# A change to a kernel

A Trainium2 kernel in raw Bass. Each change is traced through the code before it is run; then its result is given, and at the end why.

## The inputs

The reference program's inputs, by name, type and shape:

~~~text
x: float32 [2, 512, 1024]
ctx_4096: float32 [2, 1024, 1024]
L0_attn_attn_qkvw: float32 [1024, 3072]
L0_attn_attn_qkvb: float32 [3072]
L0_attn_attn_ow: float32 [1024, 1024]
L0_attn_attn_ob: float32 [1024]
L0_xattn_x1_scale: float32 [1]
L0_xattn_x1_zp: float32 [1]
L0_xattn_x2_scale: float32 [1]
L0_xattn_x2_zp: float32 [1]
L0_ffn_W_base: float32 [1024, 1024]
L0_ffn_b_base: float32 [1024]
L0_ffn_W_router: float32 [8, 1024]
L0_ffn_A: float32 [8, 16, 1024]
L0_ffn_B: float32 [8, 1024, 16]
~~~

## The kernel

This version passes the check below. Parts that the changes do not touch are left out, as marked.

~~~python
import concourse.bass as bass
from concourse import mybir
from concourse.alu_op_type import AluOpType as ALU
from contextlib import ExitStack
def decoder_layer(nc, xT, x, wqkv, qkvb, ow, ob, ctx_in, scales, wbT, bb, art, bt, out):
    f32, f32r, bf16, f16, u32 = mybir.dt.float32, mybir.dt.float32r, mybir.dt.bfloat16, mybir.dt.float16, mybir.dt.uint32
    ACT = mybir.ActivationFunctionType
    AX = mybir.AxisListType.X
    P = 128
    H = x.shape[1]
    TOK = x.shape[0]
    NB = ctx_in.shape[0]
    S = TOK // NB
    KT = H // P
    HD = 32
    HPG = P // HD
    G = H // P
    QT = S // P
    NS = HPG * QT
    UNITS = G * NB
    SM_SCALE = float(HD) ** -0.5
    NE = 8
    ER = art.shape[2] - NE
# ... lines 24 to 33 left out
    with es:
# ... lines 35 to 38 left out
        big_hi = at("big_hi", 0, [P, NB, KT, S], f32r)
        big_lo = at("big_lo", 32, [P, NB, KT, S], f32r)
        big_raw = at("big_raw", 32, [P, NB, KT, S], f32)
        warm = at("warm", 140, [P, S], bf16)
        w_hi = at("w_hi", 64, [P, 3, KT, P], f32r)
        w_lo = at("w_lo", 76, [P, 3, KT, P], f32r)
        w_raw = at("w_raw", 88, [P, 3, KT, P], f32)
        q_hi = at("q_hi", 100, [P, S], f32r)
        q_lo = at("q_lo", 102, [P, S], f32r)
        k_hi = at("k_hi", 104, [P, S], f32r)
        k_lo = at("k_lo", 106, [P, S], f32r)
        qp = at("qp", 108, [P, 2, HPG, S], f32r)
        kp = at("kp", 124, [P, 2, HPG, S], f32r)
        probs = at("probs", 140, [P, HPG, QT, S], f32)
        v_nat = at("v_nat", 172, [P, 2, QT, P], f32)
        vT = at("vT", 176, [P, S], f32)
        l_col = at("l_col", 178, [P, 2, NS], f32)
        r_row = at("r_row", 178.25, [NS, P], f32)
        r_all = at("r_all", 186, [P, S], f32)
        ctxs = at("ctxs", 188, [P, S], f32)
# ... lines 59 to 62 left out
        c_raw = at("c_raw", 192, [P, H], f32)
        ob_sb = at("ob_sb", 200, [P, H], f32)
        c_q = at("c_q", 204, [P, H], bf16)
# ... lines 66 to 70 left out
        c_sum = at("c_sum", 182, [P, NB, H], f16)
# ... lines 72 to 77 left out
        c2 = at("c2", 64, [P, NB, KT, H], bf16)
# ... lines 79 to 83 left out
        quant = at("quant", 140, [P, H], f32)
        qtmp = at("qtmp", 132, [P, 2, H], f32)
        xres = at("xres", 124, [P, 2, H], f32)
        x1s = [at(f"x1s{q}", off, [P, H], f32) for q, off in enumerate((176, 172, 148, 152))]
        wb_raw = [at(f"wb_raw{h}", off, [P, KT, S], f32) for h, off in enumerate((156, 32))]
        wb_lo = [at(f"wb_lo{h}", off, [P, KT, S], f32r) for h, off in enumerate((156, 32))]
        wb_hi = [at(f"wb_hi{h}", off, [P, KT, S], f32r) for h, off in enumerate((64, 16))]
        corr = at("corr", 180, [P, NB, H], f32)
        c1 = at("c1", 188, [P, H], bf16)
        c1_sum = at("c1_sum", 191.75, [P, 2], f32)
        x2T = at("x2T", 0, [P, KT, P], f32)
        x2T_hi = [at(f"x2T_hi{q}", 4 + 4 * q, [P, KT, P], f32r) for q in range(2)]
        x2T_lo = [at(f"x2T_lo{q}", off, [P, KT, P], f32r) for q, off in enumerate((12, 104))]
        art_sb = at("art_sb", 108, [P, KT, ER + NE], f32)
        bt_hi = at("bt_hi", 100, [P, H], f32r)
        bt_lo = at("bt_lo", 144, [P, H], f32r)
        hw = at("hw", 120.5, [P, ER], f32)
        hwT_hi = at("hwT_hi", 121, [P, P], f32r)
        hwT_lo = at("hwT_lo", 121.5, [P, P], f32r)
        r3 = at("r3", 124, [P, 2, H], f32)
        bt_raw = at("bt_raw", 144, [P, H], f32)
        xb = at("xb", 180, [P, 2, H], f32)
        x2s = at("x2s", 192, [P, 2, H], f32)
        bb_sb = at("bb_sb", 200, [P, H], f32)
        banks = [es.enter_context(nc.psum_tensor(f"bank{i}", [P, 512], f32)) for i in range(8)]
# ... lines 109 to 114 stand in the diff
            return MAX[1] if isinstance(u, int) and u == UNITS - 2 else CTX
        out_banks = ((1, 7), (0, 2), (3, 4), (1, 7), (0, 2), (1, 7), (0, 2), (1, 7))
        sum_banks = ((5, 6), (0, 2))
        product_banks, c1_bank = (5, 6), 3
        base_banks, x2_banks, hidden_bank, hw_bank = ((0, 2), (1, 7)), (5, 6), 4, 3
        first_x2_banks = (0, 2)
        ctx_d = nc.dram_tensor("ctx_scratch", [H, TOK], f32).ap()
        c2_d = nc.dram_tensor("c2_scratch", [NB * KT, P, H], bf16).ap()
        x2_d = nc.dram_tensor("x2_scratch", [TOK, H], f32).ap()
        r_d = nc.dram_tensor("r_scratch", [NS, P], f32).ap()
        r_heads = r_d.rearrange("(j t) q -> j (t q)", t=QT)
        ow_v = ow.rearrange("(k p) n -> p k n", p=P)
        wb_v = wbT.rearrange("(k p) n -> p k n", p=P)
        ctx_v = ctx_d.rearrange("(k p) t -> p k t", p=P)
        ctx_tiles = ctx_in.rearrange("b (k p) n -> (b k) p n", p=P)
        names = """x_hi_ok x_lo_ok wq_hi wq_lo bias_in const_in w_in w_hi_ok w_split proj_done hi_ok lo_ok vT_ok vt_mm v_ok
        max_mm rowmax m_mm m_hi_ok m_ok shift_in st_mm exp_ok sum_ok pv_mm r_ok r_mm r_row_ok r_out r_in ctx_ok
        ctx_out const_ok idb_ok ctxq_in ctxq_1 ctxq_2 ctxq_ok c2_out ow_hi ow_lo wb_in const_w
        cs_mm corr_ok sc_ok
        cx_pool cx_hi_ok cx_lo_ok cx_split cx7_hi cx7_lo xr_ok a_half a_mm r1_half r1_ok st1 mv1 ve1 rstd1 nm1 x1_ok qp1 qp2 c1_ok tr_mm c1T_ok
        b_mm k1 kc_ok x1c_ok t_ok r2_ok st2 mv2 ve2 rstd2 nm2 x2_ok
        bt_in bt_hi_ok bt_ok art_in wb_hi wb_lo_even wb_lo_odd xt_mm xt_ok xthi_ok xtlo_ok h_mm rv1 rv2 rv3 re_ok
        rw1 weights comb_ok hw_ok hwt_mm hwthi_ok hwtlo_ok c_mm c_half xb_ok r3_ok st3 mv3 ve3 rstd3 nm3
        wv_hi o_ok o_first o_second r3_half passed plus_ok ctx_added scale_q w_scaled warm_ok""".split()
        sem = {n: es.enter_context(nc.semaphore(n)) for n in names}
        big_in = [[es.enter_context(nc.semaphore(f"big_in{b}_{k}")) for k in range(KT)] for b in range(NB)]
        c2_in = [es.enter_context(nc.semaphore(f"c2_in{b}")) for b in range(NB)]
        wv_in = es.enter_context(nc.semaphore("wv_in"))
        by_parity = {n: [es.enter_context(nc.semaphore(f"{n}_{q}")) for q in range(2)]
                     for n in ("a_in", "xr_in", "x2_in", "x2_out", "o_out")}
        packed = [es.enter_context(nc.semaphore(f"packed{j}")) for j in range(HPG)]
        block = es.enter_context(nc.Block())
        def steps_of(eng, step):
            step(0, 0, 0)
            step(1, 1, 0)
            step(2, 0, 1)
            step(3, 1, 1)
            with eng.Fori(2, G - 1) as g:
                step(2 * g, 0, g)
                step(2 * g + 1, 1, g)
            for s in range(UNITS - 2, UNITS + 2):
                step(s, s % 2, s // 2)
        def stages(s):
            if not isinstance(s, int):
# ... lines 159 to 162 left out
        def score_slot(n, second):
            return 6 + (34 * n + 14) // 15 if second else 2 + (38 * n + 14) // 15
        def transposed_slot(n, third):
            return 8 + (39 * n + 14) // 15 if third else 2 + 3 * n
        def raw_home(n):
            return n if n < 2 else 2 + n % 2
        def max_bank(s, n):
            return MAX[1 - n % 2] if isinstance(s, int) and s == UNITS else MAX[n % 3]
        def wait_alone(eng, semaphore, value):
            eng.wait_ge(semaphore, value)
            eng.sem_inc(sem["passed"], 1)
        def bank(i, lo=0, hi=512):
            return banks[i][:, lo:hi]
        @block.sync
        def _(sp):
            def load_x(b, k):
                sp.dma_start(big_raw[:, b, k], xT[k * P:(k + 1) * P, b * S:(b + 1) * S]).then_inc(big_in[b][k], 16)
# ... lines 180 to 187 stand in the diff
                load_x(1, k)
            for n in range(4):
                sp.dma_start(sc[:, n:n + 1], scales[n].rearrange("(a n) -> a n", a=1).to_broadcast([P, 1])).then_inc(sem["const_in"], 16)
            def pack(s, par, j, which):
                rows = slice(j * HD, (j + 1) * HD)
                if which == "q":
                    parts = ((qp, 0, q_hi), (qp, PACK_HI2, q_lo), (qp, PACK_LO, q_hi))
                else:
                    parts = ((kp, 0, k_hi), (kp, PACK_HI2, k_hi), (kp, PACK_LO, k_lo))
                if not isinstance(s, int) or s >= 2:
                    sp.wait_ge(sem["st_mm"], NS * (s - 2) + QT * (j + 1))
                for dst, row, src in parts:
                    sp.dma_start(dst[row:row + HD, par, j, :].bitcast(f32), src[rows, :].bitcast(f32)).then_inc(packed[j], 16)
            def load_ow(h, projected):
                sp.wait_ge(sem["proj_done"], projected)
                for k in range(0, KT, KT // 2):
                    sp.dma_start(big_raw[:, h, k:k + KT // 2], ow_v[:, k:k + KT // 2, h * S:(h + 1) * S]).then_inc(big_in[h][k], 16)
            def load_c2(b):
                sp.wait_ge(sem["c2_out"], 16 * KT * (b + 1))
# ... lines 207 to 214 left out
            def store_context(u, q, gu):
                wait_alone(sp, sem["ctx_ok"], u + 1)
                sp.dma_start(ctx_d[bass.ds(gu * P, P), q * S:(q + 1) * S], ctxs[:, :]).then_inc(sem["ctx_out"], 16)
# ... lines 218 to 222 left out
            def spread_recip(u):
# ... lines 224 to 226 left out
                for j in range(HPG):
                    sp.dma_start(r_all[j * HD:(j + 1) * HD, :], r_heads[j:j + 1, :].to_broadcast([HD, S])).then_inc(sem["r_in"], 16)
# ... lines 229 to 233 left out
            def step(s, par, g):
                proj, maxima, finish = stages(s)
                if proj:
                    if not isinstance(s, int) or s >= 1:
                        wait_alone(sp, sem["ctxq_ok"], s)
                    sp.dma_start(c_raw[:, :], ctx_tiles[bass.ds(s, 1)].rearrange("a p n -> (a p) n")).then_inc(sem["ctxq_in"], 16)
                begin = isinstance(s, int) and s == 0
                def load_w():
# ... lines 242 to 244 left out
                    sp.dma_start(w_raw[:].rearrange("p a k c -> p (a k c)"), wq_v[bass.ds(g + 1, 1)].rearrange("a p n -> (a p) n")).then_inc(sem["w_in"], 16)
# ... lines 246 to 256 left out
                if isinstance(s, int) and s == UNITS - 1:
                    sp.wait_ge(sem["w_split"], 3 * G - 1 + FIRST)
                    sp.wait_ge(sem["ctx_out"], 16 * (UNITS - 3))
# ... lines 260 to 266 left out
                    wait_alone(sp, sem["lo_ok"], 2 * s + 2)
                    if not begin:
                        pack(s, par, 0, "k")
                        pack(s, par, 1, "k")
                    if 2 not in early:
                        pack(s, par, 2, "q")
                if maxima:
                    store_shift(s, par)
                if isinstance(s, int) and s >= UNITS - 2:
                    load_ow(s + 2 - UNITS, 3 * s + 3)
                if proj:
                    pack(s, par, 2, "k")
                    if 3 not in early:
                        pack(s, par, 3, "q")
                    pack(s, par, 3, "k")
                    if begin:
                        load_w()
                if proj:
                    wait_alone(sp, sem["ctxq_ok"], s + 1)
                    sp.dma_start(c2_d[bass.ds(s, 1)].rearrange("a p n -> (a p) n"), c_q[:, :]).then_inc(sem["c2_out"], 16)
                if isinstance(s, int) and s == 1:
                    sp.dma_start(ob_sb[:, :], ob.rearrange("(a n) -> a n", a=1).to_broadcast([P, H])).then_inc(sem["const_w"], 16)
            step(0, 0, 0)
            step(1, 1, 0)
            step(2, 0, 1)
            step(3, 1, 1)
            with sp.Fori(2, G - 1) as g:
                step(2 * g, 0, g)
                step(2 * g + 1, 1, g)
            step(UNITS - 2, 0, G - 1)
            step(UNITS - 1, 1, G - 1)
            def load_residual(n):
                q = n % 2
                if n >= 2:
                    sp.wait_ge(sem["r1_ok"], n - 1)
                sp.dma_start(xres[:, q, :], x[n * P:(n + 1) * P, :]).then_inc(by_parity["xr_in"][q], 16)
            def store_x2(n):
                sp.wait_ge(sem["x2_ok"], n + 1)
                sp.dma_start(x2_d[n * P:(n + 1) * P, :], qtmp[:, n % 2, :]).then_inc(by_parity["x2_out"][n % 2], 16)
            def load_x2(n, par):
                if not isinstance(n, int) or n >= 2:
                    sp.wait_ge(sem["xb_ok"], n - 1)
                    wait_alone(sp, sem["xt_mm"], n - 1)
# ... lines 310 to 312 left out
            def store(n, par):
                wait_alone(sp, sem["o_ok"], n + 1)
# ... lines 315 to 332 left out
            sp.wait_ge(sem["ctx_out"], 16 * (UNITS - 1))
            load_tile(4)
            sp.wait_ge(sem["a_mm"], 2)
            load_c2(1)
            load_tile(5)
            load_residual(4)
            for k in range(KT):
                sp.dma_start(wb_raw[0][:, k], wbT[k * P:(k + 1) * P, 0:S]).then_inc(sem["wb_in"], 16)
            sp.dma_start(bt_raw[:, :], bt).then_inc(sem["bt_in"], 16)
            load_tile(6)
            load_residual(5)
            store_x2(0)
            load_tile(7)
            store_x2(1)
            load_x2(0, 0)
            load_residual(6)
            store_x2(2)
            load_x2(1, 1)
            load_residual(7)
            store_x2(3)
            sp.wait_ge(sem["xr_ok"], NT)
            sp.dma_start(bb_sb[:, :], bb.rearrange("(a n) -> a n", a=1).to_broadcast([P, H])).then_inc(sem["bt_in"], 16)
            sp.wait_ge(sem["a_mm"], NT - 1)
            sp.dma_start(art_sb[:, :, :], art).then_inc(sem["art_in"], 16)
            sp.wait_ge(sem["a_half"], NT)
            for k in range(0, KT, KT // 2):
                sp.dma_start(wb_raw[1][:, k:k + KT // 2], wb_v[:, k:k + KT // 2, S:2 * S]).then_inc(sem["wb_in"], 16)
            store_x2(4)
            store_x2(5)
            load_x2(2, 0)
            load_x2(3, 1)
            store(0, 0)
            store_x2(6)
            store(1, 1)
            store_x2(7)
            for q in range(2):
                sp.wait_ge(by_parity["x2_out"][q], 16 * NT // 2)
            with sp.Fori(2, NT // 2) as i:
                load_x2(2 * i, 0)
                store(2 * i - 2, 0)
                load_x2(2 * i + 1, 1)
                store(2 * i - 1, 1)
            store(NT - 2, 0)
            for done, cols in (("o_second", slice(LAST_ACT, H)), ("o_first", slice(0, LAST_ACT))):
                sp.wait_ge(sem[done], 1)
                sp.dma_start(out[(NB * S - P):NB * S, cols], r3[:, 1, cols]).then_inc(by_parity["o_out"][1], 16)
# ... lines 379 to 381 left out
        def _(pe):
# ... lines 383 to 388 left out
            def out_group(n, h, k):
# ... lines 390 to 409 left out
                if n == 0:
                    pe.wait_ge(sem["ow_lo"], h * KT + k + 1)
# ... lines 412 to 418 left out
            def step(s, par, g):
# ... lines 420 to 422 left out
                def transpose_v():
# ... lines 424 to 428 left out
                    if isinstance(s, int) and s == 1:
                        pe.wait_ge(sem["const_ok"], 1)
# ... lines 431 to 433 left out
                def project(n):
# ... lines 435 to 459 left out
                    mm = split_mm(dst, (w_hi[:, piece, k, :], w_lo[:, piece, k, :]),
# ... lines 461 to 488 left out
                def score_t(n):
                    j, t = n // QT, n % QT
                    if n == 0:
                        pe.wait_ge(sem["shift_in"], 32 * (s - 1))
                        if isinstance(s, int) and s == 2:
                            pe.wait_ge(sem["plus_ok"], 1)
# ... lines 495 to 544 left out
                if first:
                    pe.wait_ge(sem["warm_ok"], 1)
# ... lines 547 to 574 left out
            def column_sums(b):
                pe.wait_ge(sem["ctx_added"], UNITS // NB * (b + 1))
# ... lines 577 to 593 left out
            def context_product(m):
# ... lines 595 to 601 left out
                if m == NT - 1:
                    pe.wait_ge(sem["xt_ok"], 2)
                for h in range(2):
                    for k in range(KT):
                        mm = nc.tensor.matmul(bank(product_banks[h]), c1T[:, m % 2, k, :], c2[:, m // (NT // 2), k, h * 512:(h + 1) * 512],
                                              start=(k == 0), stop=(k == KT - 1))
                mm.then_inc(sem["b_mm"], 1)
            def transpose_x2(n, par, i):
                pe.wait_ge(by_parity["x2_in"][par], 16 * (i + 1))
                if isinstance(n, int) and n == 0:
                    pe.wait_ge(sem["r1_ok"], NT - 1)
                    into = first_x2_banks
                else:
                    pe.wait_ge(sem["xt_ok"], n)
                    into = x2_banks
                    if isinstance(n, int) and n <= 2:
                        pe.wait_ge(sem["t_ok"], NT - 2 + n)
                for k in range(KT):
                    mm = nc.tensor.transpose(bank(into[k // 4], (k % 4) * P, (k % 4 + 1) * P), x2s[:, par, k * P:(k + 1) * P], ident[:, :])
                mm.then_inc(sem["xt_mm"], 1)
            def hidden(n):
                pe.wait_ge(sem["xt_ok"], n + 1)
                if isinstance(n, int) and n == 0:
                    pe.wait_ge(sem["art_in"], 16)
                else:
                    pe.wait_ge(sem["hw_ok"], n)
                for k in range(KT):
                    mm = nc.tensor.matmul(banks[hidden_bank][:, 0:ER + NE], x2T[:, k, :], art_sb[:, k, :], start=(k == 0), stop=(k == KT - 1))
                mm.then_inc(sem["h_mm"], 1)
            def base(n, par, h):
                if h == 0:
                    pe.wait_ge(sem["xtlo_ok"], n + 1)
                    if not isinstance(n, int) or n >= 2:
                        pe.wait_ge(sem["r3_ok"], n - 1)
                    elif n == 1:
                        pe.wait_ge(sem["r1_ok"], NT)
                for k in range(KT):
                    if isinstance(n, int) and n == 0:
                        pe.wait_ge(sem["wb_lo_odd" if k % 2 else "wb_lo_even"], h * KT // 2 + k // 2 + 1)
                    split_mm(bank(base_banks[par][h]), (x2T_hi[par][:, k, :], x2T_lo[par][:, k, :]),
                             (wb_hi[h][:, k], wb_lo[h][:, k]), k, -1)
            def last_quarters(n, par):
                for q in range(2):
                    dst = banks[x2_banks[q]][:, 0:256]
                    cols = slice(q * 256, (q + 1) * 256)
                    bt_cols = slice(512 + q * 256, 768 + q * 256)
                    for k in range(KT):
                        if q == 0 and k == 4:
                            experts(n, par, (0,))
                        split_mm(dst, (x2T_hi[par][:, k, :], x2T_lo[par][:, k, :]),
                                 (wb_hi[1][:, k, cols], wb_lo[1][:, k, cols]), k, -1)
# ... lines 653 to 663 left out
            def experts(n, par, halves=(0, 1)):
                pe.wait_ge(sem["hwtlo_ok"], n + 1)
                if isinstance(n, int) and n == 0:
                    pe.wait_ge(sem["bt_ok"], 1)
# ... lines 668 to 712 left out
            for h in range(2):
                out_project(7, h)
            transpose_c1(6)
            transpose_x2(0, 0, 0)
            context_product(5)
            hidden(0)
            context_product(6)
            last_step(0, 0, 0, True)
            last_step(1, 1, 0, True)
            with pe.Fori(1, NT // 2 - 1) as i:
                last_step(2 * i, 0, i, True)
                last_step(2 * i + 1, 1, i, True)
            last_step(NT - 2, 0, NT // 2 - 1, True)
            last_step(NT - 1, 1, NT // 2 - 1, False)
        @block.scalar
        def _(act):
            def split_x(b, ks):
# ... lines 730 to 735 stand in the diff
            act.wait_ge(wv_in, 16)
            for half in (slice(0, KT // 2), slice(KT // 2, KT)):
                nc.scalar.activation(w_hi[:, 2, half].rearrange("p k c -> p (k c)"), w_raw[:, 2, half].rearrange("p k c -> p (k c)"), ACT.Identity).then_inc(sem["wv_hi"], 1)
            def step(s, par, g):
                proj, maxima, finish = stages(s)
                prev = not isinstance(s, int) or s >= 1
                def exp_scores(i):
                    j, t = i // QT, i % QT
                    act.wait_ge(sem["st_mm"], NS * (s - 2) + i + 1)
                    if i == 0 and (not isinstance(s, int) or s >= 3):
                        act.wait_ge(sem["pv_mm"], s - 2)
                    nc.scalar.activation(probs[:, j, t, :], bank(ST0 + i % 2), ACT.Exp).then_inc(sem["exp_ok"], 1)
                def exp_sum(n):
                    act.wait_ge(sem["rowmax"], NS * (s - 1) + n + 1)
                    nc.scalar.activation(bank(max_bank(s, n)), bank(max_bank(s, n)), ACT.Exp, bias=m_col[:, n:n + 1],
                                         accum_out=l_col[:, 1 - par, n:n + 1]).then_inc(sem["sum_ok"], 1)
                done, turned, third = 0, 0, isinstance(s, int) and s == 2
# ... lines 753 to 769 left out
                if proj:
                    act.wait_ge(sem["proj_done"], 3 * s + 3)
                    if not prev:
                        act.wait_ge(sem["scale_q"], 1)
# ... lines 774 to 793 left out
            def normalise_x1(n):
                act.wait_ge(sem["nm1"], n + 1)
                nc.scalar.activation(x1s[n % 4][:, :], x1s[n % 4][:, :], ACT.Identity, scale=mv[:, 3 * (n % 2), 2:3], bias=mv[:, 3 * (n % 2), 3:4]).then_inc(sem["x1_ok"], 1)
# ... lines 797 to 801 left out
                nc.scalar.activation(quant[:, :], x1s[n % 4][:, :], ACT.Relu, scale=sc[:, 4:5], bias=sc[:, 1:2]).then_inc(sem["qp1"], 1)
            def centre_c1(n):
                act.wait_ge(sem["qp2"], n + 1)
                if n == 0:
                    act.wait_ge(sem["ctx_out"], 16 * (UNITS - 1))
# ... lines 807 to 811 left out
            def copy_c1T(m):
# ... lines 813 to 815 left out
                nc.scalar.activation(c1T[:, m % 2].rearrange("p k c -> p (k c)"), banks[c1_bank][:, :].bitcast(bf16), ACT.Copy).then_inc(sem["c1T_ok"], 1)
            def scale_product(m):
# ... lines 818 to 821 left out
                for h in range(2):
                    last = nc.scalar.activation(qtmp[:, m % 2, h * 512:(h + 1) * 512], bank(product_banks[h]), ACT.Identity,
                                                scale=sc[:, 5:6], bias=kcol[:, 1:2])
                last.then_inc(sem["t_ok"], 1)
            def normalise_x2(m):
                act.wait_ge(sem["nm2"], m + 1)
                nc.scalar.activation(qtmp[:, m % 2, :], x1s[m % 4][:, :], ACT.Identity, scale=mv[:, 1 + m % 2, 2:3], bias=mv[:, 1 + m % 2, 3:4]).then_inc(sem["x2_ok"], 1)
            def round_wb(h, k):
                act.wait_ge(sem["wb_in"], 16 * (KT + 2 * h))
# ... lines 831 to 834 left out
                nc.scalar.activation(wb_hi[h][:, k], wb_raw[h][:, k], ACT.Identity).then_inc(sem["wb_hi"], 1)
            def copy_x2T(n, into=x2_banks):
                act.wait_ge(sem["xt_mm"], n + 1)
                if not isinstance(n, int) or n >= 1:
                    act.wait_ge(sem["h_mm"], n)
                    act.wait_ge(sem["xtlo_ok"], n)
                for h in range(2):
                    mm = nc.scalar.activation(x2T[:, 4 * h:4 * h + 4, :].rearrange("p k c -> p (k c)"), bank(into[h]), ACT.Copy)
                mm.then_inc(sem["xt_ok"], 1)
            def exp_logits(n):
                act.wait_ge(sem["rv3"], n + 1)
                nc.scalar.activation(rt[:, 8:16], rt[:, 0:8], ACT.Exp, bias=rt[:, 16:17]).then_inc(sem["re_ok"], 1)
            def normalise_out(n, par):
                act.wait_ge(sem["nm3"], n + 1)
                nc.scalar.activation(r3[:, par, :], r3[:, par, :], ACT.Identity, scale=mv[:, 0, 2:3], bias=mv[:, 0, 3:4]).then_inc(sem["o_ok"], 1)
# ... lines 850 to 911 left out
            def last_step(n, par, more):
# ... lines 913 to 918 left out
                nc.scalar.activation(r3[:, par, 0:LAST_ACT], r3[:, par, 0:LAST_ACT], ACT.Identity, scale=mv[:, 0, 2:3], bias=mv[:, 0, 3:4]).then_inc(sem["o_first"], 1)
# ... lines 920 to 926 left out
        def _(pool):
            def split_w(g_next, piece, done):
                pool.wait_ge(sem["w_in"], 16 * g_next)
                wait_alone(pool, sem["proj_done"], done)
                if piece == 0:
                    nc.gpsimd.tensor_scalar(w_raw[:, 0], w_raw[:, 0], SM_SCALE, 0.0, ALU.mult, ALU.add).then_inc(sem["w_scaled"], 1)
                    wait_alone(pool, sem["w_scaled"], g_next)
                nc.gpsimd.tensor_scalar(w_hi[:, piece], w_raw[:, piece], 1.0, 0.0, ALU.mult, ALU.add).then_inc(sem["w_hi_ok"], 1)
                pool.wait_ge(sem["w_hi_ok"], 3 * g_next + piece + FIRST - 1)
                nc.gpsimd.tensor_tensor(w_lo[:, piece], w_raw[:, piece], w_hi[:, piece].bitcast(f32), ALU.subtract).then_inc(sem["w_split"], 1)
            def split_first_wk(k):
                pool.wait_ge(big_in[0][k], 32)
                nc.gpsimd.tensor_scalar(w_hi[:, 1, k], w_raw[:, 1, k], 1.0, 0.0, ALU.mult, ALU.add).then_inc(sem["w_hi_ok"], 1)
                pool.wait_ge(sem["w_hi_ok"], k + 1)
                nc.gpsimd.tensor_tensor(w_lo[:, 1, k], w_raw[:, 1, k], w_hi[:, 1, k].bitcast(f32), ALU.subtract).then_inc(sem["w_split"], 1)
            nc.gpsimd.memset(ident[:, :], 0.0).then_inc(sem["idb_ok"], 1)
            nc.gpsimd.memset(ones16[:, :], 1.0).then_inc(sem["idb_ok"], 1)
            nc.gpsimd.memset(columns[:, :], 0.0).then_inc(sem["idb_ok"], 1)
            nc.gpsimd.memset(consts[:, 0:1], -0.5).then_inc(sem["idb_ok"], 1)
            nc.gpsimd.iota(iota[:, :], [[1, NE]], channel_multiplier=0, allow_small_or_imprecise_dtypes=True).then_inc(sem["idb_ok"], 1)
            pool.wait_ge(sem["idb_ok"], 5)
            nc.gpsimd.affine_select(out=ident[:, :], in_=ident[:, :], compare_op=ALU.not_equal, fill=1.0,
                                    base=0, pattern=[[-1, P]], channel_multiplier=1).then_inc(sem["idb_ok"], 1)
            pool.wait_ge(sem["idb_ok"], 6)
            nc.gpsimd.tensor_copy(identb[:, :], ident[:, :]).then_inc(sem["const_ok"], 1)
            for k in range(KT):
                split_first_wk(k)
            pool.wait_ge(sem["wv_hi"], 2)
            nc.gpsimd.tensor_tensor(w_lo[:, 2, KT // 2:KT], w_raw[:, 2, KT // 2:KT], w_hi[:, 2, KT // 2:KT].bitcast(f32), ALU.subtract).then_inc(sem["w_split"], 1)
            pool.wait_ge(sem["w_split"], FIRST + 2)
            nc.gpsimd.memset(kp[SHIFT:SHIFT + 2, :, :, :].bitcast(f32), 1.0).then_inc(sem["plus_ok"], 1)
            pool.wait_ge(sem["plus_ok"], 1)
            nc.gpsimd.memset(c_sum[:, :, :], 0.0).then_inc(sem["plus_ok"], 1)
            pool.wait_ge(sem["plus_ok"], 2)
            def add_context(s, b):
                wait_alone(pool, sem["ctxq_ok"], s + 1)
                if not isinstance(s, int) or s >= 1:
                    wait_alone(pool, sem["ctx_added"], s)
                nc.gpsimd.tensor_tensor(c_sum[:, b], c_sum[:, b], c_q[:, :], ALU.add).then_inc(sem["ctx_added"], 1)
            def split_ow(h, k):
                pool.wait_ge(big_in[h][k // 4 * 4], 48 - 16 * h)
                nc.gpsimd.tensor_scalar(big_hi[:, h, k], big_raw[:, h, k], 1.0, 0.0, ALU.mult, ALU.add).then_inc(sem["ow_hi"], 1)
                pool.wait_ge(sem["ow_hi"], h * KT + k + 1)
                nc.gpsimd.tensor_tensor(big_lo[:, h, k], big_raw[:, h, k], big_hi[:, h, k].bitcast(f32), ALU.subtract).then_inc(sem["ow_lo"], 1)
            def step(s, par, g, b):
                proj, maxima, finish = stages(s)
                split = proj and par == 1 and (not isinstance(s, int) or s < UNITS - 1)
# ... lines 974 to 976 left out
                if proj:
# ... lines 978 to 980 left out
                    wait_alone(pool, sem["ctxq_in"], 16 * (s + 1))
                    if isinstance(s, int) and s == 0:
                        pool.wait_ge(sem["sc_ok"], 3)
                    nc.gpsimd.tensor_scalar(c_raw[:, :], c_raw[:, :], sc[:, 6:7], sc[:, 3:4], ALU.mult, ALU.add).then_inc(sem["ctxq_1"], 1)
                if split:
# ... lines 986 to 991 left out
                if proj and (second or not split) and not (isinstance(s, int) and s == UNITS - 1):
                    add_context(s, b)
            def split_tile(n):
                home, q, ks = n if n < 2 else 2 + n % 2, n % 2, slice(0, KT - 1)
                pool.wait_ge(by_parity["a_in"][q], 16 * (n // 2 + 1))
                if n == 0:
                    pool.wait_ge(sem["ctxq_ok"], UNITS)
# ... lines 999 to 1004 left out
                nc.gpsimd.tensor_scalar(cx_hi[home][:, ks], cx_raw[raw_home(n)][:, ks], 1.0, 0.0, ALU.mult, ALU.add).then_inc(sem["cx_pool"], 1)
                pool.wait_ge(sem["cx_pool"], n + 1)
                nc.gpsimd.tensor_tensor(cx_lo[home][:, ks], cx_raw[raw_home(n)][:, ks], cx_hi[home][:, ks].bitcast(f32), ALU.subtract).then_inc(sem["cx_lo_ok"], 1)
            step(0, 0, 0, 0)
            step(1, 1, 0, 0)
            step(2, 0, 1, 0)
            step(3, 1, 1, 0)
            for b in range(NB):
                with pool.Fori(2 + b * (G // NB - 2), G // NB + b * (G // NB - 1)) as g:
                    step(2 * g, 0, g, b)
                    step(2 * g + 1, 1, g, b)
            step(UNITS - 2, 0, G - 1, 1)
            step(UNITS - 1, 1, G - 1, 1)
            for k in range(KT // 2, KT):
                split_ow(0, k)
            add_context(UNITS - 1, 1)
            split_tile(0)
            split_tile(1)
            for k in range(KT):
                split_ow(1, k)
            split_tile(2)
            def residual(n):
                if n == 0:
                    pool.wait_ge(sem["const_w"], 16)
                pool.wait_ge(by_parity["xr_in"][n % 2], 16 * (n // 2 + 1))
                nc.gpsimd.tensor_tensor(xres[:, n % 2, :], xres[:, n % 2, :], ob_sb[:, :], ALU.add).then_inc(sem["xr_ok"], 1)
            def rstd(ve, ok, n, row):
                pool.wait_ge(sem[ve], n)
                nc.gpsimd.tensor_tensor(mv[:, row, 2:3], mv[:, row, 1:2], consts[:, 0:1], ALU.pow).then_inc(sem[ok], 1)
            def add_correction(m):
                pool.wait_ge(sem["corr_ok"], m // (NT // 2) + 1)
                pool.wait_ge(sem["qp1"], m + 1)
                nc.gpsimd.tensor_tensor(x1s[m % 4][:, :], x1s[m % 4][:, :], corr[:, m // (NT // 2), :], ALU.add).then_inc(sem["x1c_ok"], 1)
            def split_wb(h, k):
                pool.wait_ge(sem["wb_hi"], h * KT + k + 1)
                nc.gpsimd.tensor_tensor(wb_lo[h][:, k], wb_raw[h][:, k], wb_hi[h][:, k].bitcast(f32), ALU.subtract).then_inc(sem["wb_lo_odd"], 1)
            def add_bias(n, par, i):
                pool.wait_ge(by_parity["x2_in"][par], 16 * (i + 1))
                if not isinstance(n, int) or n >= 2:
                    pool.wait_ge(sem["r3_ok"], n - 1)
                elif n == 1:
                    pool.wait_ge(sem["x1c_ok"], NT)
                nc.gpsimd.tensor_tensor(xb[:, par, :], x2s[:, par, :], bb_sb[:, :], ALU.add).then_inc(sem["xb_ok"], 1)
            def rstd1(n):
                rstd("ve1", "rstd1", n + 1, 3 * (n % 2))
# ... lines 1050 to 1087 left out
            pool.wait_ge(sem["bt_in"], 32)
            add_bias(0, 0, 0)
            rstd2(5)
            add_correction(7)
            add_bias(1, 1, 0)
            rstd("ve3", "rstd3", 1, 0)
            rstd2(6)
            rstd("ve3", "rstd3", 2, 0)
            rstd2(7)
            with pool.Fori(1, NT // 2 - 1) as i:
                add_bias(2 * i, 0, i)
                rstd("ve3", "rstd3", 2 * i + 1, 0)
                add_bias(2 * i + 1, 1, i)
                rstd("ve3", "rstd3", 2 * i + 2, 0)
            add_bias(NT - 2, 0, NT // 2 - 1)
            pool.wait_ge(sem["hwtlo_ok"], NT - 1)
            add_bias(NT - 1, 1, NT // 2 - 1)
            rstd("ve3", "rstd3", NT - 1, 0)
            rstd("ve3", "rstd3", NT, 0)
        @block.vector
# ... lines 1108 to 1124 stand in the diff
            dve.wait_ge(sem["scale_q"], 1)
            def quant_constants():
                dve.wait_ge(sem["const_in"], 16 * 4)
                nc.vector.reciprocal(sc[:, 4:5], sc[:, 0:1])
                nc.vector.reciprocal(sc[:, 6:7], sc[:, 2:3])
                nc.vector.tensor_scalar(sc[:, 5:6], sc[:, 0:1], sc[:, 2:3], None, ALU.mult)
                nc.vector.tensor_scalar(sc[:, 7:8], sc[:, 1:2], 0.0, QMAX, ALU.max, ALU.min)
                nc.vector.tensor_scalar(sc[:, 8:9], sc[:, 3:4], 0.0, QMAX, ALU.max, ALU.min).then_inc(sem["sc_ok"], 1)
                dve.wait_ge(sem["sc_ok"], 1)
                nc.vector.tensor_scalar(sc[:, 7:9], sc[:, 7:9], MAGIC, -MAGIC, ALU.add, ALU.add).then_inc(sem["sc_ok"], 1)
                dve.wait_ge(sem["sc_ok"], 2)
                nc.vector.tensor_tensor(sc[:, 9:10], sc[:, 7:8], sc[:, 1:2], ALU.subtract)
                nc.vector.tensor_tensor(sc[:, 10:11], sc[:, 8:9], sc[:, 3:4], ALU.subtract).then_inc(sem["sc_ok"], 1)
                dve.wait_ge(sem["sc_ok"], 3)
                for n in range(2):
                    last = nc.vector.tensor_scalar(consts[:, 1 + n:2 + n], sc[:, 7 + n:8 + n], MAGIC, None, ALU.add)
                last.then_inc(sem["sc_ok"], 1)
                dve.wait_ge(sem["sc_ok"], 4)
            def divide(u):
                dve.wait_ge(sem["r_in"], 16 * HPG * (u + 1))
                dve.wait_ge(sem["pv_mm"], u + 1)
                if isinstance(u, int) and u >= UNITS - 1:
                    dve.wait_ge(sem["ctx_out"], 16 * (u - 1))
                elif not isinstance(u, int) or u >= 1:
                    dve.wait_ge(sem["ctx_out"], 16 * u)
                nc.vector.tensor_tensor(ctxs[:, :], bank(context_bank(u)), r_all[:, :], ALU.mult).then_inc(sem["ctx_ok"], 1)
# ... lines 1151 to 1165 left out
            def step(s, par, g):
# ... lines 1167 to 1180 left out
                def clip_context(s):
                    dve.wait_ge(sem["ctxq_1"], s + 1)
                    if not isinstance(s, int) or s >= 1:
                        dve.wait_ge(sem["c2_out"], 16 * s)
                    nc.vector.tensor_scalar(c_raw[:, :], c_raw[:, :], 0.0, QMAX, ALU.max, ALU.min).then_inc(sem["ctxq_2"], 1)
                def round_context(s):
                    dve.wait_ge(sem["ctxq_2"], s + 1)
                    if not isinstance(s, int) or s >= 1:
                        dve.wait_ge(sem["ctx_added"], s)
                    nc.vector.tensor_scalar(c_q[:, :], c_raw[:, :], MAGIC, consts[:, 2:3], ALU.add, ALU.subtract).then_inc(sem["ctxq_ok"], 1)
# ... lines 1191 to 1247 left out
            def column_correction(b):
                dve.wait_ge(sem["cs_mm"], b + 1)
                for h in range(2):
                    last = nc.vector.tensor_scalar(corr[:, b, h * 512:(h + 1) * 512], bank(sum_banks[b][h]), sc[:, 9:10], sc[:, 5:6], ALU.mult, ALU.mult)
# ... lines 1252 to 1266 left out
            nc.vector.tensor_scalar(sc[:, 11:12], sc[:, 9:10], sc[:, 10:11], float(H), ALU.mult, ALU.mult).then_inc(sem["sc_ok"], 1)
            nc.vector.tensor_scalar(consts[:, 3:4], consts[:, 1:2], -1.0, None, ALU.mult).then_inc(sem["sc_ok"], 1)
# ... lines 1269 to 1282 left out
            def minus_mean(row, n, ok, done):
                dve.wait_ge(sem[ok], n)
                nc.vector.tensor_scalar(mv[:, row, 3:4], mv[:, row, 0:1], mv[:, row, 2:3], -1.0, ALU.mult, ALU.mult).then_inc(sem[done], 1)
# ... lines 1286 to 1301 left out
            def row_correction(m):
# ... lines 1303 to 1305 left out
                nc.vector.tensor_scalar(kcol[:, 0:1], c1_sum[:, m % 2:m % 2 + 1], sc[:, 10:11], sc[:, 11:12], ALU.mult, ALU.add).then_inc(sem["k1"], 1)
                dve.wait_ge(sem["k1"], m + 1)
                nc.vector.tensor_scalar(kcol[:, 1:2], kcol[:, 0:1], sc[:, 5:6], None, ALU.mult).then_inc(sem["kc_ok"], 1)
# ... lines 1309 to 1317 left out
            def split_wb(h, k):
                dve.wait_ge(sem["wb_hi"], h * KT + k + 1)
                nc.vector.tensor_tensor(wb_lo[h][:, k], wb_raw[h][:, k], wb_hi[h][:, k].bitcast(f32), ALU.subtract).then_inc(sem["wb_lo_even"], 1)
            def split_x2T(n, par):
                dve.wait_ge(sem["xt_ok"], n + 1)
                if not isinstance(n, int) or n >= 2:
                    dve.wait_ge(sem["c_mm"], n - 1)
                nc.vector.tensor_copy(x2T_hi[par][:].rearrange("p k c -> p (k c)"), x2T[:].rearrange("p k c -> p (k c)")).then_inc(sem["xthi_ok"], 1)
                dve.wait_ge(sem["xthi_ok"], n + 1)
                nc.vector.tensor_tensor(x2T_lo[par][:, :, :], x2T[:, :, :], x2T_hi[par][:, :, :].bitcast(f32), ALU.subtract).then_inc(sem["xtlo_ok"], 1)
            def route(n):
                logits = banks[hidden_bank][:, ER:ER + NE]
                wait_alone(dve, sem["h_mm"], n + 1)
                nc.vector.max(rt[:, 0:8], logits).then_inc(sem["rv1"], 1)
                wait_alone(dve, sem["rv1"], n + 1)
                nc.vector.max_index(ridx[:, :], rt[:, 0:8], logits).then_inc(sem["rv2"], 1)
                nc.vector.tensor_scalar(rt[:, 16:17], rt[:, 0:1], -1.0, None, ALU.mult).then_inc(sem["rv3"], 1)
                dve.wait_ge(sem["rv2"], n + 1)
                nc.vector.tensor_copy(rt[:, 21:23], ridx[:, 0:2]).then_inc(sem["rw1"], 1)
                dve.wait_ge(sem["re_ok"], n + 1)
# ... lines 1338 to 1341 left out
                nc.vector.tensor_scalar(rt[:, 19:21], rt[:, 8:10], rt[:, 18:19], SCALING, ALU.mult, ALU.mult).then_inc(sem["weights"], 1)
                dve.wait_ge(sem["weights"], 4 * n + 3)
                dve.wait_ge(sem["rw1"], n + 1)
                for e in range(2):
                    last = nc.vector.tensor_scalar(rt[:, 24 + 8 * e:32 + 8 * e], iota[:, :], rt[:, 21 + e:22 + e], rt[:, 19 + e:20 + e],
                                                   ALU.is_equal, ALU.mult)
# ... lines 1348 to 1353 left out
                nc.vector.tensor_tensor(hw[:, :].rearrange("p (e r) -> p e r", r=R), banks[hidden_bank][:, 0:ER].rearrange("p (e r) -> p e r", r=R),
                                        rt[:, 24:32].unsqueeze(2).to_broadcast([P, NE, R]), ALU.mult).then_inc(sem["hw_ok"], 1)
# ... lines 1356 to 1406 left out
            dve.wait_ge(sem["bt_in"], 16)
            dve.wait_ge(sem["cx_split"], NT // 2)
            nc.vector.tensor_copy(bt_hi[:, :], bt_raw[:, :]).then_inc(sem["bt_hi_ok"], 1)
            dve.wait_ge(sem["bt_hi_ok"], 1)
            nc.vector.tensor_tensor(bt_lo[:, :], bt_raw[:, :], bt_hi[:, :].bitcast(f32), ALU.subtract).then_inc(sem["bt_ok"], 1)
# ... lines 1412 to 1444 left out
            def output_stats(n, par, i):
# ... lines 1446 to 1454 left out
                if not isinstance(n, int) or n >= 1:
                    dve.wait_ge(sem["o_ok"], n)
# ... lines 1457 to 1459 left out
            def last_step(n, par, i, more):
# ... lines 1461 to 1469 left out
                dve.wait_ge(sem["o_ok"], n)
                parts = st[:].rearrange("p q a b -> p (q a) b")
                for part, (lo, hi) in enumerate(((0, 512), (512, 768), (768, 1024))):
# ... lines 1473 to 1477 left out
                    nc.vector.tensor_tensor(r3[:, par, lo:hi], source, xb[:, par, lo:hi], ALU.add).then_inc(sem["r3_half"], 1)
                    dve.wait_ge(sem["r3_half"], part + 1)
# ... lines 1480 to 1487 left out
                nc.vector.tensor_scalar(r3[:, par, LAST_ACT:H], r3[:, par, LAST_ACT:H], mv[:, 0, 2:3], mv[:, 0, 3:4], ALU.mult, ALU.add).then_inc(sem["o_second"], 1)
# ... lines 1489 to 1511 left out
def kernel(x, ctx_4096, L0_attn_attn_qkvw, L0_attn_attn_qkvb, L0_attn_attn_ow, L0_attn_attn_ob,
# ... lines 1513 to 1517 left out
    P = 128
    B, S, H = x.shape
    G = H // P
    c = np.ascontiguousarray
    x2d = np.asarray(x).reshape(B * S, H)
    arrays = {
        "xT": c(x2d.T),
# ... lines 1525 to 1528 left out
        "ob": c(L0_attn_attn_ob),
# ... lines 1530 to 1535 left out
    ar = np.concatenate([np.asarray(L0_ffn_A).reshape(E * R, H), np.asarray(L0_ffn_W_router)], axis=0)
    arrays["art"] = c(ar.T.reshape(G, P, E * R + E).transpose(1, 0, 2))
    arrays["bt"] = c(np.asarray(L0_ffn_B).transpose(0, 2, 1).reshape(E * R, H))
    nc = bacc.Bacc("TRN2", target_bir_lowering=False, num_devices=1)
    aps = [nc.dram_tensor(f"in_{n}", a.shape, mybir.dt.from_np(a.dtype), kind="ExternalInput").ap() for n, a in arrays.items()]
    out = nc.dram_tensor("out", (B * S, H), mybir.dt.float32, kind="ExternalOutput").ap()
    decoder_layer(nc, *aps, out)
    r = run_bass_kernel_spmd(nc, [{f"in_{n}": a for n, a in arrays.items()}], core_ids=[0])
    return r.results[0]["out"].reshape(B, S, H)
~~~

## The check

Each version is built for the chip and then run in the instruction-level simulator with its race detector on. The run must end, and the outputs must be finite and agree with the reference within bounds. A version can fail by a data race, a semaphore race, a deadlock, NaN or inf, wrong values, a read of memory that it has not written, or a refusal by the build. The simulator fills memory that was never written with NaN and refuses most reads of bytes that still belong to an earlier tile.

## Change 1, to the kernel above

~~~diff
--- before.py
+++ after.py
@@ -109,6 +109,7 @@
         PROJ0, PROJ1, ST0, CTX = 0, 1, 4, 6
         MAX = (2, 3, 7)
         LAST_ACT = 384
+        BY_ACT = (1, 2)
         def rows_bank(s):
             return CTX if isinstance(s, int) and s == UNITS else PROJ0
         def context_bank(u):
@@ -180,8 +181,9 @@
             wq_v = wqkv.rearrange("g p a k c -> g p (a k c)")
             for k in range(KT):
                 sp.dma_start(w_raw[:, 0:2, k], wqkv[0, :, 0:2, k]).then_inc(big_in[0][k], 16)
-                load_x(0, k)
-                if k == 0:
+                if k not in BY_ACT:
+                    load_x(0, k)
+                if k == 2:
                     sp.dma_start(bias[:, :, :], qkvb).then_inc(sem["bias_in"], 16)
             sp.dma_start(w_raw[:, 2], wqkv[0, :, 2]).then_inc(wv_in, 16)
             for k in range(KT):
@@ -730,6 +732,10 @@
                 for k in ks:
                     act.wait_ge(big_in[b][k], 32 - 16 * b)
                     nc.scalar.activation(big_hi[:, b, k], big_raw[:, b, k], ACT.Identity).then_inc(sem["x_hi_ok"], 1)
+                    if b == 0 and k >= 2:
+                        nc.scalar.activation(w_hi[:, 0, k], w_raw[:, 0, k], ACT.Copy, scale=SM_SCALE).then_inc(sem["wq_hi"], 1)
+            for k in BY_ACT:
+                act.dma_start(big_raw[:, 0, k], xT[k * P:(k + 1) * P, 0:S]).then_inc(big_in[0][k], 16)
             split_x(0, range(KT))
             act.wait_ge(sem["bias_in"], 16)
             nc.scalar.activation(bias[:, :, 0], bias[:, :, 0], ACT.Copy, scale=SM_SCALE).then_inc(sem["scale_q"], 1)
@@ -1108,17 +1114,22 @@
         def _(dve):
             nc.vector.memset(warm[:, :], 1.0).then_inc(sem["warm_ok"], 1)
             def split_wq(k):
-                dve.wait_ge(big_in[0][k], 32)
-                nc.vector.tensor_scalar(w_hi[:, 0, k], w_raw[:, 0, k], SM_SCALE, None, ALU.mult).then_inc(sem["wq_hi"], 1)
-                dve.wait_ge(sem["wq_hi"], k + 1)
+                if k < 2:
+                    dve.wait_ge(big_in[0][k], 32)
+                    nc.vector.tensor_scalar(w_hi[:, 0, k], w_raw[:, 0, k], SM_SCALE, None, ALU.mult).then_inc(sem["wq_hi"], 1)
+                    dve.wait_ge(sem["wq_hi"], k + 1)
+                else:
+                    dve.wait_ge(sem["wq_hi"], k + 1)
                 nc.vector.scalar_tensor_tensor(w_lo[:, 0, k], w_raw[:, 0, k], SM_SCALE, w_hi[:, 0, k].bitcast(f32),
                                                ALU.mult, ALU.subtract).then_inc(sem["wq_lo"], 1)
             def split_x(b, ks):
                 for k in ks:
-                    if b == 0:
+                    if b == 0 and k < 2:
                         split_wq(k)
                     dve.wait_ge(sem["x_hi_ok"], b * KT + k + 1)
                     nc.vector.tensor_tensor(big_lo[:, b, k], big_raw[:, b, k], big_hi[:, b, k].bitcast(f32), ALU.subtract).then_inc(sem["x_lo_ok"], 1)
+                    if b == 0 and k >= 2:
+                        split_wq(k)
             split_x(0, range(KT))
             dve.wait_ge(sem["wv_hi"], 1)
             nc.vector.tensor_tensor(w_lo[:, 2, 0:KT // 2], w_raw[:, 2, 0:KT // 2], w_hi[:, 2, 0:KT // 2].bitcast(f32), ALU.subtract).then_inc(sem["wq_lo"], 1)
~~~

### Trace

1. The hunks in order.
- Constants: `BY_ACT = (1, 2)` is added. No buffer is touched.
- SP preamble: `load_x(0, k)` is skipped for k = 1 and 2, and the bias load moves from k = 0 to k = 2. It touches `big_raw[:, 0, 1..2]`, `big_in[0][1..2]`, `bias` and `bias_in`.
- ACT: two DMAs are added into `big_raw[:, 0, 1]` and `big_raw[:, 0, 2]`. In `split_x`, for b = 0 and k >= 2, an activation writes `w_hi[:, 0, k]` and increments `wq_hi`.
- DVE: `split_wq(k)` keeps the `w_hi` write and the `wq_hi` increment for k = 0 and 1 only. For k >= 2 it only waits on `wq_hi` and writes `w_lo[:, 0, k]`, and it is called after the `big_lo` subtraction.

2. Do the `big_in` counts still close? For k = 1, SP issues `sp.dma_start(w_raw[:, 0:2, k], ...)` with +16, and ACT issues `act.dma_start(big_raw[:, 0, k], ...)` with +16. The waits in ACT, in Pool's `split_first_wk` and in DVE for k < 2 are all for 32, which is the sum of both DMAs. ACT waits for `32 - 16 * b` = 32 at b = 0. No printed early wait asks for 16 on `big_in[0][k]`, so the order in which the two DMAs land does not matter. The Trainium skill's page "DMA: Bandwidth & Descriptors" warns that an intermediate count of two DMAs sharing a semaphore proves nothing. Here only the full sum is used, so both have landed.

3. Is the later reuse of these semaphores disturbed? `load_ow(0, ...)` increments `big_in[0][0]` and `big_in[0][4]`, and `split_ow(0, k)` waits for 48 on index `k // 4 * 4`. Indices 1 and 2 get no third increment. The value is 32 + 16 = 48 at indices 0 and 4. This closes.

4. Do the ACT-issued DMAs have legal operands and the right source? The source is `xT[k * P:(k + 1) * P, 0:S]`, the same as `load_x(0, k)` with b = 0. The destination is `[128, S]` f32 with matching dtype, without transpose or cast, so the ACT queue may issue it. `big_raw` at 32 KiB shares bytes with `big_lo`. The only early writer of those bytes in this chunk is DVE's `big_lo[:, 0, k]`, behind `dve.wait_ge(sem["x_hi_ok"], b * KT + k + 1)`. ACT reaches that increment only after `big_in[0][k]` stands at 32. The load therefore precedes the overwrite.

5. The bias load: `if k == 2:` is true once, so `bias_in` still gets the same single +16. ACT waits for 16 after `split_x(0, range(KT))`, whose waits do not depend on the bias. No cycle arises.

6. Is the new activation legal and fed? `nc.scalar.activation(w_hi[:, 0, k], w_raw[:, 0, k], ACT.Copy, scale=SM_SCALE)` goes SBUF to SBUF, and the same function with an immediate scale serves the bias. For k = 2, `w_raw[:, 0, 2]` arrives with the SP DMA counted by `big_in[0][2]` >= 32, which ACT has awaited just above. The value is `w_raw * SM_SCALE` rounded to f32r, the same product as the DVE form. `w_lo` subtracts the stored `w_hi`, so the split stays consistent.

7. Can DVE for k >= 2 read too soon? For k = 2 it has passed `x_hi_ok` >= 3, which follows ACT's wait for both DMAs, so `w_raw` is present. It then waits for `wq_hi` >= 3. If the first two counts are its own, the third can only be ACT's k = 2, as ACT increments in its own order. For k = 7 it waits for 8 = 2 + 6. The total agrees. There is no deadlock either: ACT's increment for k waits only on `big_in`, never on DVE.

8. Now the low counts of `wq_hi`. There are two producers. DVE increments at k = 0 and 1. ACT increments at k = 2..7. DVE at k = 0 issues
`nc.vector.tensor_scalar(w_hi[:, 0, k], ...).then_inc(sem["wq_hi"], 1)` and then `dve.wait_ge(sem["wq_hi"], k + 1)`, a wait for 1. Is ACT's first `wq_hi` increment forced to come after that wait? ACT's path to it is: the two DMA issues, `big_in[0][0]` >= 32, x_hi 0, `big_in[0][1]` >= 32, x_hi 1, `big_in[0][2]` >= 32, x_hi 2, then `w_hi[:, 0, 2]`. None of these waits names a semaphore that DVE increments. The DMAs behind `big_in` come from SP and ACT, and SP's preamble issues them with no DVE wait in the printed loop.

9. So with DVE delayed at k = 0, ACT's k = 2 increment can bring `wq_hi` to 1 before DVE's own `tensor_scalar` completes. The wait for 1 then passes on the wrong increment. The next instruction, `scalar_tensor_tensor(w_lo[:, 0, 0], ..., w_hi[:, 0, 0])`, reads what DVE is still writing. The Trainium skill's VectorE page states that the DRAIN does not make a same-engine read-after-write safe and names the semaphore among the things that remove the stale read. Program order on DVE does not replace the wait.

10. Same question at k = 1: DVE waits for 2. Its k = 0 increment plus ACT's k = 2 increment also make 2, without DVE's k = 1 write. In between, DVE waits for `x_hi_ok` >= 1, which orders ACT before DVE, the wrong direction. Nothing holds ACT back.

11. Is the window reached by typical timing? ACT must copy three S-wide chunks, the second and third after their loads, before its first `wq_hi` increment. DVE at k = 0 and 1 needs only one 128-wide operation after each load. On the likely schedule DVE's increments come first, so values stay right and the run would not stall. The ordering is nevertheless absent, and a race detector works from orderings. The passing code keeps `wb_lo_even` for DVE and `wb_lo_odd` for Pool as separate counters in the comparable split.

12. Does the missing DVE write for k >= 2 break another consumer? PE's waits for the first projection are in omitted lines. If they count `wq_hi`, they would meet the same mixture; the omitted lines are not needed for step 9. A reload of `w_raw` over ACT's read would be safe behind `wq_lo`, because `w_lo[:, 0, k]` follows ACT's increment. The reload guard itself is omitted.

13. Weighing: the loads, counts, values and liveness close. The remaining fault is `wq_hi` with two unordered incrementers, met first at DVE's wait for 1 and again at its wait for 2. The data hazard on `w_hi[:, 0, 0]` is a consequence of that ambiguous wait and would appear only on a delayed schedule. The forecast is a report of a semaphore race on `wq_hi`.

Verdict before the run: it fails with a semaphore race (chance of passing: 8 in 100).

### Result

The version failed with a semaphore race.

~~~text
SemaphoreRace: Activation (I-3729) increments semaphore 102:wq_hi from 2 to 3 and is not ordered after DVE (I-5251)'s wait for it >= 1, which can be met by DVE (I-5249) (incremented it to 1) and also by this update: on hardware the wait may pass after either.
~~~

## Trying a fix

Steps 8 and 9 found this fault: Activation I-3729 takes `wq_hi` from 2 to 3, unordered after DVE I-5249 or I-5251's wait for 1. The repair can hold ACT's first increment behind both DVE increments; `act.wait_ge(sem["wq_hi"], 2)` at k = 2 also closes step 10.

~~~diff
--- before.py
+++ after.py
@@ -734,4 +734,6 @@
                     nc.scalar.activation(big_hi[:, b, k], big_raw[:, b, k], ACT.Identity).then_inc(sem["x_hi_ok"], 1)
                     if b == 0 and k >= 2:
+                        if k == 2:
+                            act.wait_ge(sem["wq_hi"], 2)
                         nc.scalar.activation(w_hi[:, 0, k], w_raw[:, 0, k], ACT.Copy, scale=SM_SCALE).then_inc(sem["wq_hi"], 1)
             for k in BY_ACT:
~~~

Before ACT's first increment only DVE can raise `wq_hi`, so the new wait for 2 orders counts 3 to 8 after both increments that DVE counted. DVE at k = 1 needs only `x_hi_ok` >= 1 and loads, which ACT has already passed, so no cycle forms. The total stays 8. The remaining risk is a left-out PE wait that relied on `wq_lo` coming before `x_lo_ok`; that seems unlikely. Chance of passing: 84 in 100.

The patched version passed the check.

The run confirms the order on `wq_hi` and shows no second fault; the patched version was not run on a chip. The wait cures the fault. It gives up an overlap: ACT's `w_hi[:, 0, 2]` and its later chunks now wait for DVE's work up to k = 1, which their data do not need. The forecast's risk about PE rested on left-out lines. No further place to mend shows in the printed lines.

## Why change 1 failed

The rule: an increment that a wait did not count is safe when it is ordered after that wait, or after the increments that the wait counted. The message's "may pass after either" is the case where neither holds. Before the change DVE alone incremented `wq_hi`, in its own order, so no other engine could meet its low waits.

A chip could be harmed if ACT's increment came first: DVE would then read `w_hi[:, 0, 0]` right after issuing its write. That order is unlikely by timing, and not run.

The trace in hindsight. Steps 8 and 9 decided it, and they hold: ACT's path named no semaphore of DVE's. Step 11's likely schedule agrees with the message's "from 2 to 3". The result reports nothing against the split of the loads over two queues (steps 2 to 4), which the patched version keeps. Step 10's second wait has the same gap; the message does not name it, and the one new wait closes both. Step 7's condition, that the first two counts are DVE's own, is what that wait now secures. Step 12 rested on left-out lines for PE's counts and for the reload guard of `w_raw`; step 11's timing was an estimate. Step 11 also counts too little for DVE: before its `w_hi` write at k = 1, DVE must issue `w_lo[:, 0, 0]`, wait for `x_hi_ok` >= 1 and issue the S-wide subtraction into `big_lo[:, 0, 0]`, so more than one 128-wide operation lies before it.

To carry over. When part of a loop's work moves to another engine but keeps its counter, check for every wait on that counter whether each increment of the new engine that the wait does not count is ordered after the wait, or after the increments that the wait counted; otherwise add a wait that orders it, or give the new engine its own semaphore and recount from 1.
